# A change to a kernel

A Trainium2 kernel in raw Bass. Each change is traced through the code before it is run; then its result is given, and at the end why.

## The kernel

This version passes the check below. Parts that the changes do not touch are left out, as marked.

~~~python
from contextlib import ExitStack, contextmanager
import concourse.bass as bass
from concourse import mybir
import numpy as np
F32 = mybir.dt.float32
F32R = mybir.dt.float32r
BF16 = mybir.dt.bfloat16
I32 = mybir.dt.int32
U32 = mybir.dt.uint32
U8 = mybir.dt.uint8
ALU = mybir.AluOpType
ACT = mybir.ActivationFunctionType
AX = mybir.AxisListType
P = 128
BATCH, SEQ, E = 2, 1024, 256
CTX = 77
TOKENS = BATCH * SEQ
TILES = TOKENS // P
EC = E // P
# ... lines 20 to 33 left out
BANK = 512
# ... lines 35 to 39 left out
H1, D1 = 16, 64
KEYS = SEQ + CTX
KT_TILES = SEQ // P + 1
PAIRS = H1 // 2
# ... lines 44 to 50 left out
        self.engine, self.sem, self.n = engine, sem, 0
# ... lines 52 to 57 left out
def layer_norm(nc, name, src, dst, ident, dstT=None, gain=None, shift=None, store=None):
    with phase(nc) as ctx:
        sb = lambda n, s, d=F32: ctx.enter_context(nc.sbuf_tensor(f"{name}_{n}", s, d))
        sem = lambda n: nc.alloc_semaphore(f"{name}_{n}")
# ... lines 62 to 66 left out
        turned = [ctx.enter_context(nc.psum_tensor(f"{name}_turned{i}", [P, EC, P], F32)) for i in range(4)]
# ... lines 68 to 70 left out
        block = ctx.enter_context(nc.Block())
# ... lines 72 to 92 left out
        def _(pool):
            nc.gpsimd.memset(exponent[:, :], -0.5).then_inc(exponent_set, 1)
            pool.wait_ge(exponent_set, 1)
            for g in range(TILES // LN_GROUP):
                pool.wait_ge(variance_done, g + 1)
                cols = slice(g * LN_GROUP, (g + 1) * LN_GROUP)
                nc.gpsimd.tensor_tensor(rstd[:, cols], variance[:, cols], exponent[:, cols], ALU.pow).then_inc(rstd_done, 1)
        @block.tensor
        def _(pe):
            for t in range(TILES if dstT is not None else 0):
                pe.wait_ge(dst_done, t + 1)
                if t >= 4:
                    pe.wait_ge(copied, t - 3)
                for c in range(EC):
                    ins = nc.tensor.transpose(turned[t % 4][:, c, :], dst[:, t, c * P:(c + 1) * P], ident[:, :])
                ins.then_inc(turned_done, 1)
# ... lines 109 to 121 left out
        def _(sp):
            if store is not None:
                rows, stored = store
                for t in range(TILES):
                    sp.wait_ge(dst_done, t + 1)
                    sp.dma_start(rows[t * P:(t + 1) * P, :], dst[:, t, :]).then_inc(stored, 16)
# ... lines 128 to 130 left out
        block = ctx.enter_context(nc.Block())
        @block.sync
        def _(sp):
            sp.dma_start(xres[:, :, :], x.rearrange("b (t p) e -> p (b t) e", p=P)).then_inc(x_loaded, 16)
            sp.dma_start(ident[:, :], ident_in).then_inc(x_loaded, 16)
            sp.wait_ge(x_loaded, 32)
def layer0_attention(nc, I, xres, ident):
    with phase(nc) as ctx:
        sb = lambda n, s, d=F32: ctx.enter_context(nc.sbuf_tensor(f"a0_{n}", s, d))
        sem = lambda n: nc.alloc_semaphore(f"a0_{n}")
# ... lines 141 to 188 left out
            step, bias_ready, tails = sem2("step"), sem2("bias_ready"), sem2("tails")
# ... lines 190 to 192 left out
            def _(sp):
                sp.wait_ge(tails, 1)
                sp.dma_start(rv[:, :, :, GROUP - 1, 0:D0], I["rel_v"]).then_inc(rv_loaded, 16)
                sp.wait_ge(zeroed, 1)
                for n in range(NN):
                    sp.dma_start(prob_d[n].rearrange("p j h -> p (j h)"), zeros[:, :]).then_inc(cleared, 16)
                sp.wait_ge(cleared, 16 * NN)
                sp.wait_ge(rv_loaded, 16)
            @block.gpsimd
            def _(pool):
                nc.gpsimd.memset(zeros[:, :], 0.0).then_inc(zeroed, 1)
                nc.gpsimd.memset(vpacked[:, :, :, :, :], 0.0)
# ... lines 205 to 223 left out
                            ins = nc.tensor.matmul(pq[i % 4][:, :], W["Wq"][:, c, g * P:(g + 1) * P],
                                                   xnT[:, c, n * BANK:(n + 1) * BANK], start=c == 0, stop=c == EC - 1)
# ... lines 226 to 284 left out
        probT = sb("probT", [P, 2, TURN, P])
        rsum = sb("rsum", [P, H0])
        O = sb("O", [P, H0, D0])
        OT = sb("OT", [P, EC, P])
        yb = sb("yb", [P, E])
        ps = ctx.enter_context(nc.psum_tensor("a0_ps", [P, SB, BANK], F32))
        pt = [ctx.enter_context(nc.psum_tensor(f"a0_pt{i}", [P, TURN, P], F32)) for i in range(2)]
        po = ctx.enter_context(nc.psum_tensor("a0_po", [P, H0, V0], F32))
        py = ctx.enter_context(nc.psum_tensor("a0_py", [P, BANK], F32))
# ... lines 294 to 298 left out
        p_stored, t_done, t_out, pt_used = (sem(n) for n in ("p_stored", "t_done", "t_out", "pt_used"))
        o_out, ot_done, ot_out, y_done, y_out = (sem(n) for n in ("o_out", "ot_done", "ot_out", "y_done", "y_out"))
        step = sem("step")
# ... lines 302 to 328 left out
        block = ctx.enter_context(nc.Block())
# ... lines 330 to 349 left out
        def _(pool):
            for h, key, keys, c, row in PLACES:
                nc.gpsimd.dma_start(vpacked[row:row + keys, c, :, h - first_head[c], :],
                                    vones[key:key + keys, 1, :, h, :]).then_inc(v_placed, 16)
            pool.wait_ge(v_placed, 16 * len(PLACES))
# ... lines 355 to 428 left out
            def project_outputs(i):
                pe.wait_ge(ot_out, i + 1)
                for c in range(EC):
                    ins = nc.tensor.matmul(py[:, E:2 * E], OT[:, c, :], Wo[:, c, :], start=c == 0, stop=c == EC - 1)
                ins.then_inc(y_done, 1)
# ... lines 434 to 514 left out
            def normalise(i):
                dve.wait_ge(pt_used, round_ends[value_order[i]])
                if i:
                    dve.wait_ge(ot_done, i)
                s.after(nc.vector.reciprocal(rsum[:, :], po[:, :, D0]))
                nc.vector.tensor_tensor(O[:, :, :], po[:, :, 0:D0],
                                        rsum[:, :].unsqueeze(2).to_broadcast([P, H0, D0]), ALU.mult).then_inc(o_out, 1)
            def add_outputs(i):
                t = value_order[i]
                dve.wait_ge(y_done, i + 1)
                nc.vector.tensor_tensor(yb[:, :], py[:, E:2 * E], bo[:, :], ALU.add).then_inc(y_out, 1)
                dve.wait_ge(y_out, i + 1)
                s.after(nc.vector.tensor_tensor(xres[:, t, :], xres[:, t, :], yb[:, :], ALU.add))
# ... lines 528 to 539 left out
        sb = lambda n, s, d=F32: ctx.enter_context(nc.sbuf_tensor(f"{name}_{n}", s, d))
        sem = lambda n: nc.alloc_semaphore(f"{name}_{n}")
        Wr, br, iota, lane, before = constants
# ... lines 543 to 552 left out
        first = sb("first", [P, TILES])
# ... lines 554 to 562 left out
        part = sb("part", [P, 2, SLOT_COLS], I32)
# ... lines 564 to 578 left out
        step, shifted, exps = sem("step"), sem("shifted"), sem("exps")
        logits_done, masks_done, counts_done, hot_done, inverse_done = (
            sem(n) for n in ("logits_done", "masks_done", "counts_done", "hot_done", "inverse_done"))
        block = ctx.enter_context(nc.Block())
        @block.sync
        def _(sp):
            refill(sp, logits_done, inverse_done)
# ... lines 586 to 603 left out
        def _(act):
            act.wait_ge(shifted, 2)
            nc.scalar.activation(ex[:, :, :], less[:, :, :], ACT.Exp).then_inc(exps, 1)
            nc.scalar.activation(second[:, :], gap[:, :], ACT.Exp).then_inc(exps, 1)
# ... lines 608 to 702 left out
def experts(nc, name, layer, ident, lists, xn_rows, y_rows, up, down, bup, bdown, weights_ready, ff):
# ... lines 704 to 708 left out
    with phase(nc) as ctx:
        sb = lambda n, s, d=F32: ctx.enter_context(nc.sbuf_tensor(f"{name}_{n}", s, d))
        sem = lambda n: nc.alloc_semaphore(f"{name}_{n}")
        ps = lambda n, s: ctx.enter_context(nc.psum_tensor(f"{name}_{n}", s, F32))
# ... lines 713 to 722 left out
        py = ps("py", [P, BANK])
        gathered = [sem(f"gathered{q}") for q in range(GATHERS)]
        scattered = sem("scattered")
        xT_done, xT_out, h_done, h_out, a_done, aT_done, aT_out, y_done, y_out = (
            sem(n) for n in ("xT_done", "xT_out", "h_done", "h_out", "a_done", "aT_done", "aT_out", "y_done", "y_out"))
        step, gate_ready, sig_ready = sem("step"), sem("gate_ready"), sem("sig_ready")
        block = ctx.enter_context(nc.Block())
# ... lines 730 to 853 left out
def combine(nc, name, gates, y_rows, xres, out=None):
    with phase(nc) as ctx:
        got = [ctx.enter_context(nc.sbuf_tensor(f"{name}_got{i}", [P, TOPK, E], F32)) for i in range(4)]
        loaded = [nc.alloc_semaphore(f"{name}_loaded{i}") for i in range(4)]
        added, half = nc.alloc_semaphore(f"{name}_added"), nc.alloc_semaphore(f"{name}_half")
        stored = nc.alloc_semaphore(f"{name}_stored")
        rows = y_rows[0:DUMP, :].rearrange("(k t p) e -> t p k e", k=TOPK, p=P)
        block = ctx.enter_context(nc.Block())
        @block.sync
        def _(sp):
            for t in range(TILES):
                if t >= 4:
                    sp.wait_ge(added, t - 3)
                sp.dma_start(got[t % 4][:, :, :], rows[t]).then_inc(loaded[t % 4], 16)
        @block.scalar
        def _(act):
            if out is not None:
                tiles = out.rearrange("b (t p) e -> (b t) p e", p=P)
                for t in range(TILES):
                    act.wait_ge(added, t + 1)
                    act.dma_start(tiles[t], xres[:, t, :]).then_inc(stored, 16)
                act.wait_ge(stored, 16 * TILES)
        @block.vector
        def _(dve):
            for t in range(TILES):
                dve.wait_ge(loaded[t % 4], 16 * (t // 4 + 1))
                nc.vector.scalar_tensor_tensor(xres[:, t, :], got[t % 4][:, 0, :], gates[:, 0, t:t + 1], xres[:, t, :],
                                               ALU.mult, ALU.add).then_inc(half, 1)
                dve.wait_ge(half, t + 1)
                nc.vector.scalar_tensor_tensor(xres[:, t, :], got[t % 4][:, 1, :], gates[:, 1, t:t + 1], xres[:, t, :],
                                               ALU.mult, ALU.add).then_inc(added, 1)
def mixture(nc, I, xres, ident, layer, out=None):
# ... lines 886 to 892 left out
    y_rows = nc.dram_tensor(f"{name}_y_rows", [DUMP + BLOCKS * P, E], F32).ap()
    with phase(nc) as ctx:
        gates = ctx.enter_context(nc.sbuf_tensor(f"{name}_gates", [P, TOPK, TILES], F32))
        with ExitStack() as c2:
            sb = lambda n, s, d=F32: c2.enter_context(nc.sbuf_tensor(f"{name}_{n}", s, d))
            sem = lambda n: nc.alloc_semaphore(f"{name}_{n}")
# ... lines 899 to 904 left out
            c3 = c2.enter_context(ExitStack())
            sb3 = lambda n, s, d=F32: c3.enter_context(nc.sbuf_tensor(f"{name}_{n}", s, d))
# ... lines 907 to 909 left out
            before = sb3("before", [P, P])
# ... lines 911 to 943 left out
                    (weights_loaded, 16 * (2 * NE + 2)), ff)
        combine(nc, f"{name}c", gates, y_rows, xres, out)
class Pair:
# ... lines 947 to 979 stand in the diff
        attn = outer.enter_context(ExitStack())
        sb = lambda n, s, d=F32: attn.enter_context(nc.sbuf_tensor(f"a1_{n}", s, d))
        sem = lambda n: nc.alloc_semaphore(f"a1_{n}")
        latT = sb("latT", [P, EC, TOKENS])
        ctxT = sb("ctxT", [P, EC, BATCH * CTX])
        valid = sb("valid", [CTX, BATCH])
        gamma = sb("gamma", [P, 1])
        maskf = sb("maskf", [P, BATCH, CTX])
        with ExitStack() as c2:
            sb2 = lambda n, s, d=F32: c2.enter_context(nc.sbuf_tensor(f"a1n_{n}", s, d))
# ... lines 990 to 1021 left out
                def _(pool):
                    nc.gpsimd.memset(expo[:, :], -0.5).then_inc(expo_set, 1)
                    pool.wait_ge(expo_set, 1)
                    pool.wait_ge(var_done, 1)
                    nc.gpsimd.tensor_tensor(rstd[:, :], var[:, :], expo[:, :], ALU.pow).then_inc(rstd_done, 1)
# ... lines 1027 to 1045 left out
                def _(pe):
                    pe.wait_ge(cn_done, BATCH)
                    for b in range(BATCH):
                        for e in range(EC):
                            ins = nc.tensor.transpose(pc[:, e, b, 0:CTX], cn[:, b, e * P:(e + 1) * P], ident[0:CTX, 0:CTX])
                    ins.then_inc(pc_done, 1)
                @block.scalar
                def _(act):
                    act.wait_ge(loaded, 144)
                    act.wait_ge(pc_done, 1)
                    for e in range(EC):
                        nc.scalar.activation(ctxT[:, e, :].rearrange("p (b k) -> p b k", b=BATCH), pc[:, e, :, 0:CTX],
                                             ACT.Identity, bias=cnb[:, e:e + 1], scale=cng[:, e:e + 1])
            layer_norm(nc, "a1lat", xres, lat, ident)
            layer_norm(nc, "a1ln", lat, lat2, ident, latT, gain=lng, shift=lnb)
            with nc.Block() as block:
                @block.vector
                def _(dve):
# ... lines 1064 to 1066 left out
                    for e in range(EC):
                        x = ctxT[:, e, :].rearrange("p (b k) -> p b k", b=BATCH)
                        y = stand_in[:, e, :].rearrange("p (b k) -> p b k", b=BATCH)
                        first = latT[:, e, :].rearrange("p (b s) -> p b s", b=BATCH)[:, :, 0:1].to_broadcast([P, BATCH, CTX])
                        s.mark(v.tensor_tensor(x, x, maskf[:, :, :], ALU.mult))
                        s.after(v.tensor_tensor(y, first, maskn[:, :, :], ALU.mult))
                        s.after(v.tensor_tensor(x, x, y, ALU.add))
        W2 = KEYS + 1
# ... lines 1075 to 1081 stand in the diff
        kvar, qvar = sb("kvar", [P, KT_TILES * 2]), sb("qvar", [P, S * 2])
        kinv, qinv = sb("kinv", [P, KT_TILES * 2]), sb("qinv", [P, S * 2])
        expo = sb("expo", [P, KT_TILES * 2])
        one = sb("one", [P, 1])
        kdup = sb("kdup", [P, KT_TILES, 2, 2, D1])
        qdup = sb("qdup", [P, S, 2, 2, D1])
# ... lines 1088 to 1160 stand in the diff
                    half, folds = sq.rearrange("p t (h d) -> p (t h) d", h=2), FOLDS
                    for k in range(folds):
                        w = D1 >> (k + 1)
                        g_.tensor_tensor(half[:, :, 0:w], half[:, :, 0:w], half[:, :, w:2 * w], ALU.add).then_inc(summed, 1)
# ... lines 1165 to 1171 left out
                    for h in range(2):
                        src = nat[:, :, h * D1:(h + 1) * D1]
                        scale = inv[:, :].rearrange("p (t h) -> p t h", h=2)[:, :, h:h + 1].to_broadcast([P, tiles, D1])
# ... lines 1175 to 1177 left out
                for k, step in enumerate(QUERY_TURNS):
                    lo = BANK if step.endswith("b") else 0
                    pool.wait_ge(act_freed, count(pair, step, COPIED))
                    q = QHL[:, pair.parity, int(step[1]), lo:lo + BANK]
                    g_.tensor_tensor(q, qgam[:, k % 2, :], one[:, :].to_broadcast([P, BANK]), ALU.mult).then_inc(qhigh, 1)
                    pool.wait_ge(qhigh, n * 4 + (k + 1))
# ... lines 1184 to 1189 stand in the diff
                    body(Pair(i * 2 + r, 0, 0, r), False)
        @block.tensor
        def _(pe):
            t_ = nc.tensor
            def project(out, x, i, parity):
                for c in range(EC):
                    ins = t_.matmul(out, x[:, c, :], W[:, parity, i, c, :], start=c == 0, stop=c == EC - 1)
                return ins
            def piece(pair, step):
                k = PIECES.index(step)
                if k or not (isinstance(pair.g, int) and pair.g == 0):
                    before = PIECES[k - 1]
                    owner = pair if k else Pair(pair.g - 1, 0, 0, 0)
                    if before in COPIED:
                        pe.wait_ge(act_freed, count(owner, before, COPIED))
# ... lines 1205 to 1211 stand in the diff
                if step == "c":
                    project(side[0:CTX, 0:P], ctx, 1, par)
                    ins = project(side[0:CTX, P:2 * P], ctx, 2, par)
                elif len(step) == 2 and step != "Kc":
# ... lines 1216 to 1244 left out
            def turn(pair, u):
                out = slot[u % 2]
                pe.wait_ge(exped, pair.g * UNITS + (u + 1))
                for j in range(S):
                    ins = t_.transpose(out[:, j * P:(j + 1) * P], prob[:, u % 2, j * P:(j + 1) * P], ident[:, :])
                    if j == HALF - 1:
                        ins.then_inc(turned, 1)
# ... lines 1252 to 1309 stand in the diff
                    if first:
                        act.wait_ge(set_up, NSET)
                    else:
                        act.wait_ge(scaled, pair.g * 2 - (1 if step == "Ka" else 0))
                if step in QUERY_TURNS:
                    k = QUERY_TURNS.index(step)
# ... lines 1316 to 1329 stand in the diff
                else:
                    a_.activation(KHL[:, pair.parity, int(step[1]), 0, lo * P:lo * P + BANK], side[:, :], ACT.Copy).then_inc(high, 1)
            def exponentials(pair, u):
                act.wait_ge(peaked, pair.g * UNITS + (u + 1))
# ... lines 1334 to 1356 stand in the diff
                    nxt = ahead(pair, u, 1)
                    if nxt[0]:
# ... lines 1359 to 1378 stand in the diff
                        v.memset(KHL[:, p, h, part, KEYS:W2].bitcast(F32), 0.0).then_inc(padded, 1)
            for i in range(2):
                v.memset(slot[i][:, 2 * BANK:], 0.0).then_inc(padded, 1)
            def peak(pair, u):
                n = (pair.g * UNITS + u) * 3
                part = part_peak[:, u % 2, :]
# ... lines 1385 to 1387 left out
                dve.wait_ge(part_peaked, (pair.g * UNITS + u) * 2 + 2)
                v.tensor_reduce(npeak[:, u % 2:u % 2 + 1], part, AX.X, ALU.max, negate=True).then_inc(peaked, 1)
            def piece(pair, step):
                lo = HALF if step.endswith("b") else 0
                if step in SPLIT:
                    dve.wait_ge(high, count(pair, step, SPLIT))
# ... lines 1394 to 1407 stand in the diff
                    ins.then_inc(dve_freed, 1)
            def bound(pair, step):
                if step in ("Qb", "K0b"):
                    j = int(step == "K0b")
                    var = (kvar, qvar)[j]
# ... lines 1413 to 1461 stand in the diff
                    if nxt[0]:
                        peak(*nxt)
# ... lines 1464 to 1530 stand in the diff
    mixture(nc, I, xres, ident, 1, out)
PHASES = [layer0_attention, layer0_mixture, layer1_attention, layer1_mixture]
def lay_out(inputs):
    a = {n: np.asarray(v) for n, v in inputs.items()}
# ... lines 1535 to 1543 left out
    rows = np.clip(np.arange(BAND)[None, :] - (P - 1) - P * np.arange(NEAR)[:, None], -REACH, REACH) + REACH
# ... lines 1545 to 1558 left out
        out[f"L1_xattn_{n}"] = a[f"L1_xattn_{n}"].reshape(EC, P).T
    for n in ("qn_g", "kn_g"):
        out[f"L1_xattn_{n}"] = np.tile(a[f"L1_xattn_{n}"], 2)[:, None]
# ... lines 1562 to 1569 stand in the diff
    with ExitStack() as ctx:
        xres = ctx.enter_context(nc.sbuf_tensor("xres", [P, TILES, E], F32))
        ident = ctx.enter_context(nc.sbuf_tensor("ident", [P, P], F32))
# ... lines 1573 to 1588 left out
~~~

## The check

Each version is built for the chip and then run in the instruction-level simulator with its race detector on. The run must end, and the outputs must be finite and agree with the reference within bounds. A version can fail by a data race, a semaphore race, a deadlock, NaN or inf, wrong values, a read of memory that it has not written, or a refusal by the build. The simulator fills memory that was never written with NaN and refuses most reads of bytes that still belong to an earlier tile. The race detector takes semaphore waits and drains, with what follows from them, as order. Queue order serves between TensorE's matmuls and transposes, except in the row-tile case below; on another engine it does not order a compute instruction's write after an earlier compute instruction's read, whatever the distance. It also counts as data races, when nothing orders them, two engines on one PSUM bank and 32-partition quadrant, reads included; two matmuls from different row tiles of one tiling mode into one bank and quadrant; and two Pool instructions in which different Q7 cores both read or both write the same 16 partitions, the cores being counted from each operand's start partition. A wait on an engine's compute instruction covers its earlier compute instructions. Most reads of SBUF or PSUM bytes last written under another tensor's name are refused, padding included.

## Change 1, to the kernel above

~~~diff
--- before.py
+++ after.py
@@ -947,33 +947,39 @@
     def __init__(self, g, b, hp, parity):
         self.g, self.b, self.hp, self.parity = g, b, hp, parity
     def previous(self):
+        if isinstance(self.g, int):
+            return Pair(self.g - 1, *divmod(self.g - 1, PAIRS), 1 - self.parity) if self.g else None
         return Pair(self.g - 1, self.b, self.hp - 1, 1 - self.parity)
     def next(self):
         if isinstance(self.g, int):
             return Pair(self.g + 1, *divmod(self.g + 1, PAIRS), 1 - self.parity) if self.g + 1 < BATCH * PAIRS else None
         return Pair(self.g + 1, self.b, self.hp + 1, 1 - self.parity)
 UNITS = 2 * (SEQ // P)
-GROUPS = UNITS // 2
+GROUPS = UNITS // 4
 def tile_head(u):
     return u // 4 * 2 + u % 2, u // 2 % 2
+PARTS = [[8, 0], [1, 2], [3, 4], [5, 6, 7]]
 PIECES = ["Ka", "Kb", "c", "Qa", "Qb", "Va", "Vb", "K0a", "K0b", "K1a", "K1b", "Kc", "Q0a", "Q1a", "Q0b", "Q1b"]
 QUERY_TURNS = ["Q0a", "Q1a", "Q0b", "Q1b"]
-COPIED = ["Ka", "Kb", "Qa", "Qb"] + QUERY_TURNS
+COPIED = ["Ka", "Kb", "c", "Qa", "Qb", "Va", "Vb"] + QUERY_TURNS
 SPLIT = [p for p in PIECES if p not in COPIED]
 def count(pair, step, steps):
     return pair.g * len(steps) + (steps.index(step) + 1)
 def ahead(pair, u, by):
     return (pair, u + by) if u + by < UNITS else (pair.next(), u + by - UNITS)
+def group_before(pair, u, by):
+    gi = u // 4 - by
+    return (pair, gi) if gi >= 0 else (pair.previous(), gi + GROUPS)
 def all_pairs(engine, body):
     for b in range(BATCH):
+        first, last = b * PAIRS, (b + 1) * PAIRS - 1
+        body(Pair(first, b, 0, 0))
         with engine.Fori(0, PAIRS // 2 - 1) as i:
-            for r in range(2):
-                body(Pair(i * 2 + (b * PAIRS + r), b, i * 2 + r, r))
-        for hp in (PAIRS - 2, PAIRS - 1):
-            body(Pair(b * PAIRS + hp, b, hp, hp % 2))
+            for r in (1, 2):
+                body(Pair(i * 2 + (first + r), b, i * 2 + r, r % 2))
+        body(Pair(last, b, PAIRS - 1, (PAIRS - 1) % 2))
 def layer1_attention(nc, I, xres, ident):
     with phase(nc) as outer:
-        o_rows = nc.dram_tensor("a1_o_rows", [TOKENS, H1 * D1], F32).ap()
         OC = H1 * D1 // P
         Wout, bout = (outer.enter_context(nc.sbuf_tensor(f"a1o_{n}", s, F32)) for n, s in (("Wout", [P, OC, E]), ("bout", [P, E])))
         w_out_loaded = nc.alloc_semaphore("a1o_w_out_loaded")
@@ -1075,7 +1081,7 @@
         S = SEQ // P
         KHL = sb("KHL", [P, 2, 2, 2, W2], F32R)
         QHL = sb("QHL", [P, 2, 2, SEQ], F32R)
-        VHL = sb("VHL", [P, 2, KT_TILES, 2, 2, D1], F32R)
+        V = sb("V", [P, 2, KT_TILES, 2, D1])
         W = sb("W", [P, 2, 3, EC, P])
         knat, qnat = sb("knat", [P, KT_TILES, P]), sb("qnat", [P, S, P])
         square = sb("square", [P, KT_TILES, P])
@@ -1088,73 +1094,57 @@
         qgam = sb("qgam", [P, 2, BANK])
         npeak = sb("npeak", [P, 2])
         prob = sb("prob", [P, 2, KEYS])
-        probT = sb("probT", [P, 2, 2, KT_TILES, 2, P], F32R)
+        probT = sb("probT", [P, 2, KT_TILES, 2, 2 * P])
         part_peak = sb("part_peak", [P, 2, 2])
         latent_sum = sb("latent_sum", [P, 2])
         masked = sb("masked", [P, CTX])
-        rsum = sb("rsum", [P, 4, 2])
-        fold = sb("fold", [P, D1])
+        rsum = sb("rsum", [P, 2, 2, 2])
+        rwide = sb("rwide", [P, 2, 2, D1])
+        rT = sb("rT", [P, 2 * P])
         OT = sb("OT", [P, 2 * P])
-        O = sb("O", [P, 2, S, P])
         slot = [attn.enter_context(nc.psum_tensor(f"a1_slot{i}", [P, 3 * BANK], F32)) for i in range(2)]
         side = attn.enter_context(nc.psum_tensor("a1_side", [P, BANK], F32))
         po = attn.enter_context(nc.psum_tensor("a1_po", [P, BANK], F32))
-        po_t, po_n = po[:, 0:2 * P], po[:, 2 * P:2 * P + 2 * D1]
+        po_t = po[:, 0:2 * P]
         filled, act_freed, dve_freed = sem("filled"), sem("act_freed"), sem("dve_freed")
         set_up, padded, squared, bounded, powered, scaled, summed = (
             sem(n) for n in ("set_up", "padded", "squared", "bounded", "powered", "scaled", "summed"))
         high, qhigh, qlow, bank_filled, part_peaked, peaked = (
             sem(n) for n in ("high", "qhigh", "qlow", "bank_filled", "part_peaked", "peaked"))
-        exped, turned, probT_high, probT_low, row_summed, weighed, OT_out, folded, rsum_done, o_out = (
-            sem(n) for n in ("exped", "turned", "probT_high", "probT_low", "row_summed", "weighed", "OT_out", "folded",
-                             "rsum_done", "o_out"))
-        o_stored = [sem(f"o_stored{i}") for i in range(2)]
+        exped, turned, probT_act, probT_dve, row_summed, inverted, widened, r_turned, r_out = (
+            sem(n) for n in ("exped", "turned", "probT_act", "probT_dve", "row_summed", "inverted", "widened", "r_turned", "r_out"))
+        weighed, normalised, y_done, added, based = (sem(n) for n in ("weighed", "normalised", "y_done", "added", "based"))
         w_loaded = [sem(f"w_loaded{i}") for i in range(2)]
-        NSET = 9
+        NSET = 3
         FOLDS = D1.bit_length() - 1
         HALF = S // 2
         block = attn.enter_context(nc.Block())
         @block.sync
         def _(sp):
-            def load_weights(b_hp, parity):
-                for i, (name, off) in enumerate((("Wq", 0), ("Wkv", 0), ("Wkv", H1 * D1))):
-                    src = I[f"L1_xattn_{name}"].rearrange("(c p) n -> p c n", p=P)
-                    sp.dma_start(W[:, parity, i, :, :], src[:, :, bass.ds(b_hp * P + off, P)]).then_inc(w_loaded[parity], 16)
+            def load_weights(hp, parity):
+                sp.dma_start(W[:, parity].rearrange("p i c n -> p (i c n)"),
+                             I["L1_xattn_Wpair"][bass.ds(hp, 1)].rearrange("a p i c n -> p (a i c n)")
+                             ).then_inc(w_loaded[parity], 16)
             for i in range(2):
-                sp.sem_inc(o_stored[i], 16)
                 load_weights(i, i)
             def body(pair):
                 if not isinstance(pair.g, int) or pair.g + 2 < BATCH * PAIRS:
                     sp.wait_ge(filled, count(pair, PIECES[-1], PIECES))
                     load_weights((pair.hp + 2) % PAIRS if isinstance(pair.g, int) else pair.hp + 2, pair.parity)
-                sp.wait_ge(o_out, pair.g * GROUPS + (GROUPS + 2))
-                rows = o_rows[pair.b * SEQ:(pair.b + 1) * SEQ, :].rearrange("(t p) n -> p t n", p=P)
-                hp = pair.hp
-                cols = bass.ds(hp * P, P)
-                sp.dma_start(rows[:, :, cols], O[:, pair.parity, :, :]).then_inc(o_stored[pair.parity], 16)
             all_pairs(sp, body)
-            for i in range(2):
-                sp.wait_ge(o_stored[i], 16 * BATCH * PAIRS // 2 + 16)
         @block.gpsimd
         def _(pool):
             g_ = nc.gpsimd
             g_.memset(expo[:, :], -0.5).then_inc(set_up, 1)
             g_.memset(one[:, :], 1.0).then_inc(set_up, 1)
             g_.memset(knat[:, KT_TILES - 1, :], 0.0).then_inc(set_up, 1)
-            g_.memset(VHL[:, 1].bitcast(F32), 0.0).then_inc(set_up, 1)
-            g_.memset(probT[:, 1].bitcast(F32), 0.0).then_inc(set_up, 1)
-            g_.memset(rsum[:, :, :], 1.0).then_inc(set_up, 1)
-            g_.memset(OT[:, :], 0.0).then_inc(set_up, 1)
             pool.wait_ge(set_up, NSET)
             def body(pair, first):
                 n = pair.g
                 for j, (nat, dup, var, inv, step, last) in enumerate(((knat, kdup, kvar, kinv, "c", "Kc"),
                                                                       (qnat, qdup, qvar, qinv, "Qb", "Q1b"))):
                     tiles = nat.shape[1]
-                    if j == 0:
-                        pool.wait_ge(high, count(pair, step, SPLIT))
-                    else:
-                        pool.wait_ge(act_freed, count(pair, step, COPIED))
+                    pool.wait_ge(act_freed, count(pair, step, COPIED))
                     sq = square[:, 0:tiles, :]
                     g_.tensor_tensor(sq, nat[:, :, :], nat[:, :, :], ALU.mult).then_inc(squared, 1)
                     pool.wait_ge(squared, n * 2 + (j + 1))
@@ -1184,6 +1174,9 @@
                     g_.tensor_tensor(q[D1:, :], qgam[D1:, k % 2, :], q[D1:, :], ALU.subtract).then_inc(qlow, 1)
                     pool.wait_ge(qlow, n * 4 + (k + 1))
             body(Pair(0, 0, 0, 0), True)
+            pool.wait_ge(w_out_loaded, 32)
+            g_.tensor_tensor(xres[:, :, :], xres[:, :, :], bout[:, :].unsqueeze(1).to_broadcast([P, TILES, E]),
+                             ALU.add).then_inc(based, 1)
             body(Pair(1, 0, 0, 1), False)
             with pool.Fori(1, BATCH * PAIRS // 2) as i:
                 for r in range(2):
@@ -1205,7 +1198,7 @@
                     else:
                         pe.wait_ge(dve_freed, count(owner, before, SPLIT))
                 if k == 0:
-                    pe.wait_ge(w_loaded[pair.parity], (pair.g - pair.parity) * 24 + 48)
+                    pe.wait_ge(w_loaded[pair.parity], (pair.g - pair.parity) * 8 + 16)
                 b, par = pair.b, pair.parity
                 ctx = ctxT[:, :, b * CTX:(b + 1) * CTX]
                 lo = HALF if step.endswith("b") else 0
@@ -1252,58 +1245,91 @@
                 t_.transpose(out[0:CTX, SEQ:SEQ + P], prob[:, u % 2, SEQ:KEYS], ident[:, :]).then_inc(turned, 1)
             def weigh(pair, gi, part):
                 if part == 0:
-                    pe.wait_ge(probT_low, (pair.g * GROUPS + gi) * 4 + 5)
-                    pe.wait_ge(o_out, pair.g * GROUPS + (gi + 2))
+                    pe.wait_ge(probT_act, pair.g * UNITS + (gi + 1) * 4)
+                    pe.wait_ge(probT_dve, pair.g * UNITS + (gi + 1) * 4)
+                    if gi or not (isinstance(pair.g, int) and pair.g == 0):
+                        pe.wait_ge(normalised, pair.g * GROUPS + gi)
                     if gi == 0:
-                        pe.wait_ge(dve_freed, count(pair, "Vb", SPLIT))
-                for j in range(KT_TILES):
+                        pe.wait_ge(act_freed, count(pair, "Vb", COPIED))
+                for j in PARTS[part]:
                     rows = P if j < S else CTX
-                    ins = t_.matmul(po_t, VHL[0:rows, pair.parity, j, gi % 2, :, :].rearrange("p a d -> p (a d)"),
-                                    probT[0:rows, gi % 2, part, j, :, :].rearrange("p t q -> p (t q)"),
-                                    start=part == 0 and j == 0, stop=part == 1 and j == S)
-                if part == 1:
+                    for h in range(2):
+                        ins = t_.matmul(po_t[h * D1:(h + 1) * D1, :], V[0:rows, pair.parity, j, h, :], probT[0:rows, gi % 2, j, h, :],
+                                        start=j == PARTS[0][0], stop=j == PARTS[-1][-1])
+                if part == len(PARTS) - 1:
                     ins.then_inc(weighed, 1)
-            def fold_outputs(pair, gi):
-                pe.wait_ge(OT_out, pair.g * GROUPS + (gi + 3))
-                for i in range(2):
-                    ins = t_.matmul(po_n[:, i * D1:(i + 1) * D1], OT[:, i * P:(i + 1) * P], fold[:, :], start=True, stop=True)
-                ins.then_inc(folded, 1)
+            def turn_sums(pair, gi):
+                pe.wait_ge(widened, pair.g * GROUPS + (gi + 1))
+                for t in range(2):
+                    ins = t_.transpose(side[:, t * P:(t + 1) * P],
+                                       rwide[:, t, :, :].rearrange("p h d -> p (h d)"), ident[:, :])
+                ins.then_inc(r_turned, 1)
+            def project_outputs(pair, gi):
+                pe.wait_ge(normalised, pair.g * GROUPS + (gi + 1))
+                for t in range(2):
+                    ins = t_.matmul(side[:, t * E:(t + 1) * E], OT[:, t * P:(t + 1) * P],
+                                    Wout[:, bass.ds(pair.hp, 1), :].rearrange("p a n -> p (a n)"), start=True, stop=True)
+                ins.then_inc(y_done, 1)
             start = Pair(0, 0, 0, 0)
             for step in PIECES:
                 piece(start, step)
             pe.wait_ge(padded, 10)
             score(start, 0)
             score(start, 1)
-            pe.wait_ge(set_up, NSET)
+            pe.wait_ge(w_out_loaded, 32)
             def body(pair):
-                after, before = pair.next(), pair.previous()
+                after = pair.next()
                 for u in range(UNITS):
+                    one_before, two_before = group_before(pair, u, 1), group_before(pair, u, 2)
                     turn(pair, u)
-                    if u % 2 == 0:
-                        fold_outputs(*(pair, u // 2 - 2) if u >= 4 else (before, u // 2 - 2 + GROUPS))
+                    if u % 4 == 1 and two_before[0]:
+                        owner, gi = two_before
+                        if after:
+                            pe.wait_ge(act_freed if PIECES[u - 1] in COPIED else dve_freed,
+                                       count(after, PIECES[u - 1], COPIED if PIECES[u - 1] in COPIED else SPLIT))
+                        else:
+                            pe.wait_ge(r_out, owner.g * GROUPS + (gi + 1))
+                        project_outputs(owner, gi)
+                    if u % 4 == 2 and one_before[0]:
+                        owner, gi = one_before
+                        if after:
+                            pe.wait_ge(act_freed if PIECES[u - 1] in COPIED else dve_freed,
+                                       count(after, PIECES[u - 1], COPIED if PIECES[u - 1] in COPIED else SPLIT))
+                        elif two_before[0]:
+                            pe.wait_ge(added, owner.g * GROUPS + gi)
+                        turn_sums(owner, gi)
+                    if one_before[0]:
+                        weigh(*one_before, u % 4)
                     if after:
+                        if u % 4 == 1 and two_before[0]:
+                            pe.wait_ge(added, two_before[0].g * GROUPS + (two_before[1] + 1))
+                        if u % 4 == 2 and one_before[0]:
+                            pe.wait_ge(r_out, one_before[0].g * GROUPS + (one_before[1] + 1))
                         piece(after, PIECES[u])
-                    weigh(*(pair, u // 2 - 1) if u >= 2 else (before, GROUPS - 1), u % 2)
                     nxt = ahead(pair, u, 2)
                     if nxt[0]:
-                        pe.wait_ge(probT_low, (pair.g * UNITS + u) * 2 + 3)
+                        pe.wait_ge(probT_act, pair.g * UNITS + (u + 1))
+                        pe.wait_ge(probT_dve, pair.g * UNITS + (u + 1))
                         score(*nxt)
             all_pairs(pe, body)
             last = Pair(BATCH * PAIRS - 1, BATCH - 1, PAIRS - 1, (PAIRS - 1) % 2)
-            fold_outputs(last, GROUPS - 2)
-            for part in range(2):
+            pe.wait_ge(r_out, BATCH * PAIRS * GROUPS - 1)
+            project_outputs(last, GROUPS - 2)
+            pe.wait_ge(added, BATCH * PAIRS * GROUPS - 1)
+            turn_sums(last, GROUPS - 1)
+            for part in range(len(PARTS)):
                 weigh(last, GROUPS - 1, part)
-            fold_outputs(last, GROUPS - 1)
+            pe.wait_ge(r_out, BATCH * PAIRS * GROUPS)
+            project_outputs(last, GROUPS - 1)
         @block.scalar
         def _(act):
             a_ = nc.scalar
-            act.sem_inc(OT_out, 1)
             def piece(pair, step):
                 act.wait_ge(filled, count(pair, step, PIECES))
                 first = isinstance(pair.g, int) and pair.g == 0
                 lo = HALF if step.endswith("b") else 0
                 half = side[:, :].rearrange("p (t h d) -> p t h d", h=2, d=D1)
-                V = VHL[:, pair.parity]
+                Vp = V[:, pair.parity]
                 K = knat[:, :, :].rearrange("p t (h d) -> p t h d", h=2)
                 Q = qnat[:, :, :].rearrange("p t (h d) -> p t h d", h=2)
                 if step in ("Ka", "Qa"):
@@ -1316,14 +1342,14 @@
                     if k >= 2 or not first:
                         act.wait_ge(qlow, count(pair, step, QUERY_TURNS) - 2)
                     a_.activation(qgam[:, k % 2, :], side[:, :], ACT.Copy, scale=gamma[:, 0:1]).then_inc(act_freed, 1)
-                elif step in COPIED:
+                elif step in ("Ka", "Kb", "Qa", "Qb"):
                     a_.activation((K if step[0] == "K" else Q)[:, lo:lo + HALF], half, ACT.Copy).then_inc(act_freed, 1)
                 elif step == "c":
                     a_.activation(K[0:CTX, S], half[0:CTX, 0], ACT.Copy)
-                    a_.activation(V[0:CTX, S, :, 0], half[0:CTX, 1], ACT.Identity,
-                                  scale=valid[:, pair.b:pair.b + 1]).then_inc(high, 1)
+                    a_.activation(Vp[0:CTX, S], half[0:CTX, 1], ACT.Identity,
+                                  scale=valid[:, pair.b:pair.b + 1]).then_inc(act_freed, 1)
                 elif step[0] == "V":
-                    a_.activation(V[:, lo:lo + HALF, :, 0], half, ACT.Copy).then_inc(high, 1)
+                    a_.activation(Vp[:, lo:lo + HALF], half, ACT.Copy).then_inc(act_freed, 1)
                 elif step == "Kc":
                     a_.activation(KHL[:, pair.parity, :, 0, SEQ:KEYS], side[:, 0:2 * CTX].rearrange("p (h k) -> p h k", h=2),
                                   ACT.Copy).then_inc(high, 1)
@@ -1334,23 +1360,25 @@
                 bias = npeak[:, u % 2:u % 2 + 1]
                 a_.activation(prob[:, u % 2, 0:SEQ], slot[u % 2][:, 0:SEQ], ACT.Exp, bias=bias, accum_out=latent_sum[:, u % 2:u % 2 + 1])
                 a_.activation(prob[:, u % 2, SEQ:KEYS], slot[u % 2][:, SEQ:KEYS], ACT.Exp, bias=bias).then_inc(exped, 1)
-            def copy_high(pair, u):
-                n = (pair.g * UNITS + u) * 2
-                for i, (lo, hi) in enumerate(((0, HALF), (HALF, KT_TILES))):
-                    act.wait_ge(turned, n + (i + 1))
-                    a_.activation(probT[:, u // 2 % 2, 0, lo:hi, u % 2, :], slot[u % 2][:, lo * P:hi * P].rearrange("p (t q) -> p t q", q=P),
-                                  ACT.Copy).then_inc(probT_high, 1)
-            def copy_outputs(pair, gi):
-                act.wait_ge(weighed, pair.g * GROUPS + (gi + 2))
-                a_.activation(OT[:, :], po_t, ACT.Copy).then_inc(OT_out, 1)
+            def copy_first(pair, u):
+                act.wait_ge(turned, (pair.g * UNITS + u) * 2 + 1)
+                t, h = tile_head(u)
+                a_.activation(probT[:, u // 4 % 2, 0:HALF, h, u % 2 * P:(u % 2 + 1) * P],
+                              slot[u % 2][:, 0:HALF * P].rearrange("p (t q) -> p t q", q=P), ACT.Copy).then_inc(probT_act, 1)
+            def copy_sums(pair, gi):
+                act.wait_ge(r_turned, pair.g * GROUPS + (gi + 1))
+                a_.activation(rT[:, :], side[:, 0:2 * P], ACT.Copy).then_inc(r_out, 1)
             start = Pair(0, 0, 0, 0)
             for step in PIECES:
                 piece(start, step)
             exponentials(start, 0)
             def body(pair):
-                after, before = pair.next(), pair.previous()
+                after = pair.next()
                 for u in range(UNITS):
-                    copy_high(pair, u)
+                    one_before = group_before(pair, u, 1)
+                    copy_first(pair, u)
+                    if u % 4 == 2 and one_before[0]:
+                        copy_sums(*one_before)
                     early = after and PIECES[u] in ("K0a", "K0b", "Kc", "K1a", "K1b")
                     if early:
                         piece(after, PIECES[u])
@@ -1359,20 +1387,11 @@
                         exponentials(*nxt)
                     if after and not early:
                         piece(after, PIECES[u])
-                    if u % 2:
-                        copy_outputs(*(pair, u // 2 - 1) if u >= 2 else (before, GROUPS - 1))
             all_pairs(act, body)
-            copy_outputs(Pair(BATCH * PAIRS - 1, 0, 0, 0), GROUPS - 1)
+            copy_sums(Pair(BATCH * PAIRS - 1, 0, 0, 0), GROUPS - 1)
         @block.vector
         def _(dve):
             v = nc.vector
-            dve.sem_inc(probT_low, 1)
-            dve.sem_inc(rsum_done, 1)
-            dve.sem_inc(row_summed, 5)
-            for h in range(2):
-                rows = slice(h * D1, (h + 1) * D1)
-                v.tensor_copy(fold[rows, :], ident[rows, rows]).then_inc(set_up, 1)
-            dve.wait_ge(set_up, NSET)
             for p in range(2):
                 for h in range(2):
                     for part in range(2):
@@ -1394,14 +1413,6 @@
                     if step == "Kc":
                         K, src = KHL[:, pair.parity, :, :, SEQ:KEYS], side[:, 0:2 * CTX].rearrange("p (h k) -> p h k", h=2)
                         ins = v.tensor_tensor(K[:, :, 1], src, K[:, :, 0], ALU.subtract)
-                    elif step == "c":
-                        V = VHL[0:CTX, pair.parity, S]
-                        src = side[0:CTX, P:2 * P].rearrange("p (h d) -> p h d", h=2)
-                        ins = v.scalar_tensor_tensor(V[:, :, 1], src, valid[:, pair.b:pair.b + 1], V[:, :, 0], ALU.mult, ALU.subtract)
-                    elif step[0] == "V":
-                        V = VHL[:, pair.parity, lo:lo + HALF]
-                        src = side[:, :].rearrange("p (t h d) -> p t h d", h=2, d=D1)
-                        ins = v.tensor_tensor(V[:, :, :, 1], src, V[:, :, :, 0], ALU.subtract)
                     else:
                         K = KHL[:, pair.parity, int(step[1]), :, lo * P:lo * P + BANK]
                         ins = v.tensor_tensor(K[:, 1], side[:, :], K[:, 0], ALU.subtract)
@@ -1413,49 +1424,53 @@
                     dve.wait_ge(summed, pair.g * (2 * FOLDS) + (j + 1) * FOLDS)
                     sums = square[:, 0:(KT_TILES, S)[j], :].rearrange("p t (h d) -> p (t h) d", h=2)
                     v.tensor_scalar(var[:, :], sums[:, :, 0], D1 * 1e-16, None, ALU.max).then_inc(bounded, 1)
+            def copy_rest(pair, u):
+                dve.wait_ge(turned, (pair.g * UNITS + u) * 2 + 2)
+                t, h = tile_head(u)
+                v.tensor_copy(probT[:, u // 4 % 2, HALF:KT_TILES, h, u % 2 * P:(u % 2 + 1) * P],
+                              slot[u % 2][:, HALF * P:KT_TILES * P].rearrange("p (t q) -> p t q", q=P)).then_inc(probT_dve, 1)
             def row_sum(pair, u):
-                n = pair.g * UNITS + u
-                dve.wait_ge(exped, n + 1)
-                dve.wait_ge(row_summed, n + 5)
+                dve.wait_ge(exped, pair.g * UNITS + (u + 1))
+                if u or not (isinstance(pair.g, int) and pair.g == 0):
+                    dve.wait_ge(row_summed, pair.g * UNITS + u)
+                t, h = tile_head(u)
                 v.tensor_tensor_reduce(masked[:, :], prob[:, u % 2, SEQ:KEYS], maskf[:, pair.b, :], 1.0,
                                        latent_sum[:, u % 2:u % 2 + 1], ALU.mult, ALU.add,
-                                       accum_out=rsum[:, u // 2 % 4, u % 2:u % 2 + 1]).then_inc(row_summed, 1)
-            def copy_low(pair, u, i):
-                lo, hi = ((0, HALF), (HALF, KT_TILES))[i]
-                dve.wait_ge(probT_high, (pair.g * UNITS + u) * 2 + (i + 1))
-                pT = probT[:, u // 2 % 2, :, lo:hi, u % 2, :]
-                v.tensor_tensor(pT[:, 1], slot[u % 2][:, lo * P:hi * P].rearrange("p (t q) -> p t q", q=P), pT[:, 0],
-                                ALU.subtract).then_inc(probT_low, 1)
+                                       accum_out=rsum[:, u // 4 % 2, u % 2, h:h + 1]).then_inc(row_summed, 1)
             def invert(pair, gi):
-                r = rsum[:, gi % 4, :]
-                dve.wait_ge(row_summed, (pair.g * GROUPS + gi) * 2 + 7)
-                v.reciprocal(r, r).then_inc(rsum_done, 1)
+                r = rsum[:, gi % 2, :, :]
+                dve.wait_ge(row_summed, (pair.g * GROUPS + (gi + 1)) * 4)
+                v.reciprocal(r, r).then_inc(inverted, 1)
+                dve.wait_ge(inverted, pair.g * GROUPS + (gi + 1))
+                v.tensor_copy(rwide[:, :, :, :], r.unsqueeze(3).to_broadcast([P, 2, 2, D1])).then_inc(widened, 1)
             def normalise(pair, gi):
-                n = pair.g * GROUPS + (gi + 3)
-                r = rsum[:, gi % 4, :]
-                dve.wait_ge(rsum_done, n)
-                dve.wait_ge(folded, n)
-                if gi == 0:
-                    dve.wait_ge(o_stored[pair.parity], (pair.g - pair.parity) * 8 + 16)
-                t, h = tile_head(2 * gi)
-                v.tensor_tensor(O[:, pair.parity, t:t + 2, h * D1:(h + 1) * D1], po_n.rearrange("p (t d) -> p t d", t=2),
-                                r.unsqueeze(2).to_broadcast([P, 2, D1]), ALU.mult).then_inc(o_out, 1)
+                dve.wait_ge(r_out, pair.g * GROUPS + (gi + 1))
+                dve.wait_ge(weighed, pair.g * GROUPS + (gi + 1))
+                v.tensor_tensor(OT[:, :], po_t, rT[:, :], ALU.mult).then_inc(normalised, 1)
+            def add_outputs(pair, gi):
+                dve.wait_ge(y_done, pair.g * GROUPS + (gi + 1))
+                tile = pair.b * S + 2 * gi
+                x = xres[:, tile:tile + 2, :].rearrange("p t e -> p (t e)")
+                v.tensor_tensor(x, x, side[:, :], ALU.add).then_inc(added, 1)
             start = Pair(0, 0, 0, 0)
             for step in PIECES:
                 piece(start, step)
                 bound(start, step)
             peak(start, 0)
             peak(start, 1)
+            dve.wait_ge(based, 1)
             def body(pair):
-                after, before = pair.next(), pair.previous()
+                after = pair.next()
                 for u in range(UNITS):
-                    if u % 2 == 0:
-                        normalise(*(pair, u // 2 - 2) if u >= 4 else (before, u // 2 - 2 + GROUPS))
-                    copy_low(pair, u, 0)
-                    copy_low(pair, u, 1)
+                    two_before = group_before(pair, u, 2)
+                    if u % 4 == 0 and two_before[0]:
+                        normalise(*two_before)
+                    copy_rest(pair, u)
+                    if u % 4 == 1 and two_before[0]:
+                        add_outputs(*two_before)
                     row_sum(pair, u)
-                    if u % 2:
-                        invert(*(pair, u // 2 - 1) if u >= 2 else (before, GROUPS - 1))
+                    if u % 4 == 3:
+                        invert(pair, u // 4)
                     if after:
                         piece(after, PIECES[u])
                     nxt = ahead(pair, u, 2)
@@ -1464,67 +1479,12 @@
                     if after:
                         bound(after, PIECES[u])
             all_pairs(dve, body)
-            last = Pair(BATCH * PAIRS - 1, 0, 0, (PAIRS - 1) % 2)
-            invert(last, GROUPS - 1)
-            normalise(last, GROUPS - 2)
-            normalise(last, GROUPS - 1)
+            last = Pair(BATCH * PAIRS - 1, BATCH - 1, PAIRS - 1, (PAIRS - 1) % 2)
+            for gi in (GROUPS - 2, GROUPS - 1):
+                normalise(last, gi)
+                add_outputs(last, gi)
+            dve.wait_ge(added, BATCH * PAIRS * GROUPS)
         attn.close()
-        with ExitStack() as c3:
-            sb3 = lambda n, s, d=F32: c3.enter_context(nc.sbuf_tensor(f"a1o_{n}", s, d))
-            sem3 = lambda n: nc.alloc_semaphore(f"a1o_{n}")
-            o = sb3("o", [P, 4, H1 * D1])
-            oT = sb3("oT", [P, 2, OC, P])
-            yb = sb3("yb", [P, 2, E])
-            pT = [c3.enter_context(nc.psum_tensor(f"a1o_pT{i}", [P, OC, P], F32)) for i in range(2)]
-            py = [c3.enter_context(nc.psum_tensor(f"a1o_py{i}", [P, BANK], F32)) for i in range(2)]
-            t_done, t_out, y_done, y_out, added = (sem3(n) for n in ("t_done", "t_out", "y_done", "y_out", "added"))
-            o_loaded = [sem3(f"o_loaded{i}") for i in range(4)]
-            with nc.Block() as block:
-                @block.sync
-                def _(sp):
-                    for t in range(TILES):
-                        if t >= 4:
-                            sp.wait_ge(t_done, t - 3)
-                        sp.dma_start(o[:, t % 4, :], o_rows[t * P:(t + 1) * P, :]).then_inc(o_loaded[t % 4], 16)
-                @block.tensor
-                def _(pe):
-                    def project(t):
-                        pe.wait_ge(t_out, t + 1)
-                        if t >= 2:
-                            pe.wait_ge(y_out, t - 1)
-                        for c in range(OC):
-                            ins = nc.tensor.matmul(py[t % 2][:, 0:E], oT[:, t % 2, c, :], Wout[:, c, :],
-                                                   start=c == 0, stop=c == OC - 1)
-                        ins.then_inc(y_done, 1)
-                    pe.wait_ge(w_out_loaded, 32)
-                    for t in range(TILES):
-                        pe.wait_ge(o_loaded[t % 4], 16 * (t // 4 + 1))
-                        if t >= 2:
-                            pe.wait_ge(t_out, t - 1)
-                        for c in range(OC):
-                            ins = nc.tensor.transpose(pT[t % 2][:, c, :], o[:, t % 4, c * P:(c + 1) * P], ident[:, :])
-                        ins.then_inc(t_done, 1)
-                        if t:
-                            project(t - 1)
-                    project(TILES - 1)
-                @block.scalar
-                def _(act):
-                    for t in range(TILES):
-                        act.wait_ge(t_done, t + 1)
-                        if t >= 2:
-                            act.wait_ge(y_done, t - 1)
-                        nc.scalar.activation(oT[:, t % 2, :, :], pT[t % 2][:, :, :], ACT.Copy).then_inc(t_out, 1)
-                @block.vector
-                def _(dve):
-                    dve.wait_ge(w_out_loaded, 32)
-                    for t in range(TILES):
-                        dve.wait_ge(y_done, t + 1)
-                        if t >= 2:
-                            dve.wait_ge(added, t - 1)
-                        nc.vector.tensor_tensor(yb[:, t % 2, :], py[t % 2][:, 0:E], bout[:, :], ALU.add).then_inc(y_out, 1)
-                        dve.wait_ge(y_out, t + 1)
-                        nc.vector.tensor_tensor(xres[:, t, :], xres[:, t, :], yb[:, t % 2, :], ALU.add).then_inc(added, 1)
-                    dve.wait_ge(added, TILES)
 def layer0_mixture(nc, I, xres, ident):
     mixture(nc, I, xres, ident, 0)
 def layer1_mixture(nc, I, xres, ident, out=None):
@@ -1562,8 +1522,10 @@
     out["mask"] = a["mask_BxS2_bf1"].reshape(1, -1).view(np.uint8)
     out["maskT"] = a["mask_BxS2_bf1"].T.view(np.uint8)
     out["ctx"] = a["ctx_1024"]
-    for n in ("Wq", "Wkv", "Wout"):
-        out[f"L1_xattn_{n}"] = a[f"L1_xattn_{n}"]
+    wq, wkv = (a[f"L1_xattn_{n}"].reshape(EC, P, -1, P) for n in ("Wq", "Wkv"))
+    by_pair = np.stack([wq, wkv[:, :, :PAIRS], wkv[:, :, PAIRS:]]).transpose(3, 2, 0, 1, 4)
+    out["L1_xattn_Wpair"] = by_pair[[p % PAIRS for p in range(PAIRS + 1)]]
+    out["L1_xattn_Wout"] = a["L1_xattn_Wout"]
     out["L1_xattn_bout"] = a["L1_xattn_bout"][None, :]
     return {n: np.ascontiguousarray(v) for n, v in out.items()}
 def program(nc, I, out):
~~~

### Trace

1. The diff in order.
- `previous`, `GROUPS` = 4, `PARTS`, `COPIED` (now with c, Va, Vb), `group_before`; `all_pairs` peels the first and last pair of each batch.
- Buffers: `VHL` becomes F32 `V`, `probT` is regrouped, `rwide` and `rT` are new, `fold` and `O` go; `NSET` is 3.
- SP: one packed weight DMA per pair; the `o_stored` waits go.
- Pool: fewer memsets, plus a bias add into `xres`.
- PE: new `weigh`, `turn_sums`, `project_outputs`, sharing `side` with the pieces.
- ACT and DVE: `copy_first`, `copy_rest`, `copy_sums`, `invert`, `normalise`, `add_outputs`.
- The output block after `attn.close()` goes; the host adds `L1_xattn_Wpair`.

2. Set-up and space. Pool increments `set_up` three times, matching `NSET`. `padded` is 8 + 2 = 10. `probT` keeps 36864 bytes per partition, `V` takes 9216 in place of 18432, and `O` (8192) goes against 2 KiB added. Space shrinks.

3. Indices. `tile_head` gives u = 0..3 as (t0,h0), (t1,h0), (t0,h1), (t1,h1). `probT` columns `u % 2 * P` and `rsum[..., u % 2, h]` agree. `rwide[:, t]` as (h d), transposed, has the layout of `po_t`: 128 rows (h d), 256 columns (t q). `xres` tile `b*S + 2*gi` covers tiles 0 to 7 for gi 0 to 3. The arithmetic holds.

4. Does `weigh` break PSUM accumulation? The two heads write partitions 0–63 and 64–127, so they hold different quadrants; the Trainium skill's PSUM page makes zero regions independent across quadrants. Each starts at j=8 and stops at j=7. Row tiles all start at partition 0. For j=8 only 77 rows are read, and `Vp[0:CTX, S]` writes them. It holds.

5. Is `V` overwritten early? Pair g's group 3 is weighed in body g+1 at u=0..3, while pieces of g+2, of the same parity, are made. Piece c (index 2) writes tile 8 after `filled` at u=2; `PARTS[0]` read tile 8 at u=0. Va comes at u=5. PE order plus `filled` closes this.

6. `probT` and `po`. Group gi+2 reuses `probT`'s slot after `turned` at its u=0, which follows part 3 of `weigh(gi)` on PE. For `po`, `weigh` part 0 waits `normalised` at g*4+gi, all earlier groups; `normalise` waits `weighed`. Closed.

7. `rwide`, `rT`, `OT`, `rsum`. `invert(gi+1)` at u%4=3 follows `copy_rest`, whose `turned` wait covers the earlier `turn_sums(gi)` on PE. `rT` is rewritten after `r_turned`, behind `project_outputs`, which waited `normalised`. `OT` is rewritten after `add_outputs` waited `y_done`. `rsum` slots are reused after `normalise` waited `r_out`. All are ordered.

8. `side`. At u=1 PE waits for piece u-1, projects, and then waits `added` before the next piece; at u=2 it waits for piece u-1, turns the sums, and waits `r_out`. In pair 15 there is no `after`, and `project_outputs` at u=1 waits `r_out` of pair 14's group 2, which precedes Q1b. Can ACT still be reading Q1b? `turn(pair, 1)` waits `exped` for unit 1, and that exponential stands after Q1b's copy on ACT. Closed. At the end, `r_out` 63, `added` 63 and `r_out` 64 guard the last uses.

9. `xres`. Pool adds the bias and increments `based`; DVE waits `based` 1. Pair g+1's add to a tile follows pair g's through PE's `added` wait and later `turned` waits. The first trip has `two_before[0]` None until u=8 of pair 0.

10. Weights. `by_pair` is (8, P, 3, EC, 128), extended to nine rows with row 8 = pair 0. PE waits `(g - parity) * 8 + 16`: 16 at g=0, 32 at g=2, 128 at g=14. Each load adds 16. These match.

11. Which loads run? `if not isinstance(pair.g, int) or pair.g + 2 < BATCH * PAIRS` is always true inside Fori. The old loop covered hp 0..5, with 6 and 7 peeled, so at b=1 the largest looped g was 13 and its load was for pair 15. Now r is 1 or 2 and i is 0..2, so hp runs 1..6. At b=1, i=2, r=2, g is 14 and the load for a nonexistent pair 16 is issued: row 8, in bounds, into `W[:, 0]`. Overwriting pair 14's weights is safe, since `filled` for pair 14's last piece is waited for.

12. Who waits for that DMA? Parity 0 loads are the initial one and those after g = 0, 2, ..., 14: nine, total 144. The largest PE wait on `w_loaded[0]` is 128. SP's closing waits were on `o_stored` and are gone; nothing reads `W[:, 0]` afterwards. The transfer therefore has no completion wait in the printed lines.

13. Does this matter? `attn.close()` releases `W`, and `mixture(nc, I, xres, ident, 1, out)` allocates after it. The Trainium skill's DMA page says that the ordering available is the completion semaphore; placement on the same queue or engine is not a substitute. `W` lies roughly 100 KiB up the partition, after `xres`, `Wout`, `latT`, `KHL`, `QHL` and `V`. The mixture's experts' weights plausibly reach there, but their shapes are left out. So is the body of `phase`, and whether a Block's end covers outstanding DMAs is not shown. Some other printed blocks close with waits such as `act.wait_ge(stored, 16 * TILES)` and `sp.wait_ge(cleared, 16 * NN)`.

14. Weighing. The exchanges on `side`, `po`, `probT` and `V` close, and no deadlock appears in the waits. The one open access is the load of `W[:, 0]` issued at g=14, unwaited and then followed by reuse of its bytes. If the block's end does not order it, a later phase's write to the same SBUF bytes is unordered with it, on every schedule. A data race is the forecast, with real doubt because the reuse and the block end lie in unprinted lines.

Verdict before the run: it fails with a data race (chance of passing: 40 in 100).

### Result

The version failed with a semaphore race.

~~~text
SemaphoreRace: Pool (I-15028) clears semaphore 140:a1_w_loaded0 from 144 to 0 but is not ordered after these increments of it, which may then land after it:
  SP (I-5529) (incremented it to 144)
~~~

## Trying a fix

Step 12 found it: SP I-5529, which takes `a1_w_loaded0` to 144, is the load issued at g=14. PE waits for at most 128, so Pool's clear I-15028 is unordered with it. SP must wait for 144. `w_loaded[1]` ends at 128, which PE awaits.

~~~diff
--- before.py
+++ after.py
@@ -1133,4 +1133,5 @@
                     load_weights((pair.hp + 2) % PAIRS if isinstance(pair.g, int) else pair.hp + 2, pair.parity)
             all_pairs(sp, body)
+            sp.wait_ge(w_loaded[0], 16 * (BATCH * PAIRS // 2 + 1))
         @block.gpsimd
         def _(pool):
~~~

The added wait asks for 16 * 9 = 144, exactly one initial load plus eight from even g, so it can be met and orders both the clear and any reuse of `W[:, 0]` after the last transfer. In its section of the block PE never waits on SP's end, so no cycle arises. No space is added. The remaining risk is a second fault hidden behind the first message; the other exchanges appear closed. Chance of passing: 87 in 100.

The patched version passed the check.

The run confirms that a wait for 144 orders the last increment before Pool's clear; the patched version was not run on a chip. The patch cures the fault. SP now ends only when the surplus load has landed. "SP must wait for 144" is too strong: a wait on PE, or keeping g = 14 out of the loop so that the guard tests it, are other places to mend, neither of them run.

## Why change 1 failed

The deciding rule comes from the message: a semaphore's clear has to be ordered after every earlier increment of it, also one that no reader of the data needs.

Before the change g = 14 was peeled as an int, so the guard refused its load. Eight loads of 48 made 384, and PE waited for 14 × 24 + 48 = 384.

The Trainium skill's DMA page says that only the full count shows that data has landed, so a late increment could survive the clear on a chip. The load has the work of the last pairs in which to land, so actual harm is unclear and was not run.

The trace in hindsight. Steps 10 to 12 reached the cause. Step 13 stopped short. It asked whether "`attn.close()` releases `W`" makes the bytes collide with a later phase, and never asked what becomes of the semaphore that the same DMA increments. `sem = lambda n: nc.alloc_semaphore(f"a1_{n}")` and the check's list, which names a semaphore race beside a data race, raise that question, though the clear itself stands in no printed line.

Step 14 named the wrong fault: it forecast a data race and called the load "the one open access", leaving out the semaphore. Its "on every schedule" rests on its own conditions, a block end that gives no order and a later write to the same bytes, and the trace could show neither. The missing order on the semaphore needs no address. Whether the bytes also race was not reported; in the patched version SP waits for the load to land, so that suspicion goes with the same line.

To carry over. When a change moves iterations between peeled code and a `Fori` body, recount each DMA semaphore's total increments against the largest value any engine waits for. A guard that tests `isinstance(pair.g, int)` stops guarding once the iteration is in the loop, and a surplus load has to be left out, or its increment ordered before the clear of its semaphore, even if nobody reads its data.
